# A change to a kernel

A Trainium2 kernel in raw Bass. Each change is traced through the code before it is run; then its result is given, and at the end why.

## The inputs

From the reference program:

~~~python
kernel_name = 'mk_xattn_seq_d2_seqx_r8_d16588'
_drawn_inputs = setup_inputs
def setup_inputs(seed: int=0):
    np.random.seed(seed)
    _w = jnp.asarray
    def _rec_inputs():
        import jax
        import jax.numpy as jnp
        _rk = jax.random.key(seed)
        x = -0.0002928 + 1 * jax.random.normal(jax.random.fold_in(_rk, 1), (8, 100, 128), jnp.float32)
        _lenS = 100 - jax.random.randint(jax.random.fold_in(_rk, 7), (8,), 0, max(1, 100 // 4) + 1, jnp.int32)
        _lenS2 = 1444 - jax.random.randint(jax.random.fold_in(_rk, 8), (8,), 0, max(1, 1444 // 4) + 1, jnp.int32)
        _ctx_1024P = jax.random.normal(jax.random.fold_in(_rk, 11), (8, 16, 128), jnp.float32)
        _ctx_1024c = jax.random.dirichlet(jax.random.fold_in(_rk, 511), 0.3 * jnp.ones((16,), jnp.float32), (8, 1444))
        _ctx_1024t = jnp.einsum('bsk,bkd->bsd', _ctx_1024c, _ctx_1024P)
        _ctx_1024t = _ctx_1024t * jax.lax.rsqrt(jnp.mean(jnp.square(_ctx_1024t)) + 1e-12) * 0.953939
        ctx_1024 = -1.39393e-06 + 0.999914 * (_ctx_1024t + 0.3 * jax.random.normal(jax.random.fold_in(_rk, 611), (8, 1444, 128), jnp.float32))
        return (x, ctx_1024)
    x, ctx_1024 = _rec_inputs()
    def _L0_xattn_setup():
        import jax, jax.numpy as jnp
        import numpy as np
        B, Q, KV = (2, 256, 256)
        D_MODEL = 128
        N_HEADS = 16
        D_KV = 64
        EPS = 1e-06
        key = jax.random.key(seed)
        ks = jax.random.split(key, 7)
        s = 0.02
        return {'hidden_states': jax.random.normal(ks[0], (B, Q, D_MODEL), jnp.float32), 'key_value_states': jax.random.normal(ks[1], (B, KV, D_MODEL), jnp.float32), 'wq': jax.random.normal(ks[2], (D_MODEL, N_HEADS * D_KV), jnp.float32) * s, 'wk': jax.random.normal(ks[3], (D_MODEL, N_HEADS * D_KV), jnp.float32) * s, 'wv': jax.random.normal(ks[4], (D_MODEL, N_HEADS * D_KV), jnp.float32) * s, 'wo': jax.random.normal(ks[5], (N_HEADS * D_KV, D_MODEL), jnp.float32) * s, 'norm_w': jnp.ones((D_MODEL,), jnp.float32)}
    _L0_xattn_all = _L0_xattn_setup()
    _L0_xattn_in = {k: v for k, v in _L0_xattn_all.items() if k in ('wq', 'wk', 'wv', 'wo', 'norm_w')}
    del _L0_xattn_all
    def _L1_xattn_setup():
        import jax, jax.numpy as jnp
        import numpy as np
        B, SR, SF, D = (8, 256, 256, 128)
        key = jax.random.key(seed)
        k1, k2 = jax.random.split(key)
        H_real = jax.random.normal(k1, (B, SR, D), dtype=jnp.float32)
        H_fake = jax.random.normal(k2, (B, SF, D), dtype=jnp.float32)
        return {'H_real': H_real, 'H_fake': H_fake}
    _L1_xattn_all = _L1_xattn_setup()
    _L1_xattn_in = {k: v for k, v in _L1_xattn_all.items() if k in ()}
    del _L1_xattn_all
    return {'x': x, 'ctx_1024': ctx_1024, 'L0_xattn_wq': _L0_xattn_in['wq'], 'L0_xattn_wk': _L0_xattn_in['wk'], 'L0_xattn_wv': _L0_xattn_in['wv'], 'L0_xattn_wo': _L0_xattn_in['wo'], 'L0_xattn_norm_w': _L0_xattn_in['norm_w']}
def setup_inputs(seed=0):
    import zlib
    import numpy as np
    out = dict(_drawn_inputs(seed))
    spreads = {'L0_xattn_norm_w': (1.0, 0.6)}
    factors = {'L0_xattn_wq': 2.854, 'L0_xattn_wk': 2.956}
    for name, (base, spread) in spreads.items():
        noise = np.random.default_rng([zlib.crc32(name.encode()), seed]).standard_normal(out[name].shape)
        drawn = base * np.exp(spread * noise) if base else spread * noise
        out[name] = jnp.asarray(drawn.astype(out[name].dtype))
    for name, factor in factors.items():
        out[name] = (out[name] * factor).astype(out[name].dtype)
    return out
~~~

## The kernel

This version passes the check below. Parts that the changes do not touch are left out, as marked.

~~~python
from contextlib import ExitStack
import concourse.bass as bass
from concourse import mybir
F32 = mybir.dt.float32
F32R = mybir.dt.float32r
ALU = mybir.AluOpType
ACT = mybir.ActivationFunctionType
AX = mybir.AxisListType
EPS = 1e-6
DH = 64
P = 128
def bass_two_cross_attentions(nc, x, ctx_in, wq, wk, wv, wo, norm_w, out):
    B, Q, D = x.shape
    S = ctx_in.shape[1]
    H = wq.shape[1] // DH
    HP = H // 2
    R = H * Q
    TM = 124
# ... lines 19 to 22 left out
    assert D == P and 3 * TAIL <= P and R % 2 == 0 and B % 2 == 0
    LATE = -1
    ITEMS = [0, 1, 2, 3, 4, 5, 6, 7, LATE, 8, 9, 10, 11, 12]
    STEPS = len(ITEMS)
    LATE_AT = ITEMS.index(LATE)
# ... lines 28 to 37 stand in the diff
        return LATE_GROUP if item == LATE else [g for g in range(NG) if item in GROUPS[g]][0]
    def group_col(item):
# ... lines 40 to 56 stand in the diff
        if not (isinstance(value, int) and value <= 0):
            eng.wait_ge(sem, value)
    def head_cols(h):
        at = (h % 2) * HP + h // 2
        return slice(P * at, P * (at + 1))
    scratch = nc.dram_tensor("denominator_rows", [B, NT * TM], F32).ap()
    with ExitStack() as stack:
        def sb(name, shape, dt=F32):
            return stack.enter_context(nc.sbuf_tensor(name, shape, dt))
# ... lines 66 to 72 stand in the diff
        x_T = sb("x_T", [P, B * Q])
        xn_hi = sb("xn_hi", [P, B * Q], F32R)
        xn_lo = sb("xn_lo", [P, B * Q], F32R)
        wqk_hi = sb("wqk_hi", [P, H * D], F32R)
        wqk_lo = sb("wqk_lo", [P, H * D], F32R)
        wvo_hi = sb("wvo_hi", [P, H * D], F32R)
        wvo_lo = sb("wvo_lo", [P, H * D], F32R)
        q_hi = sb("q_hi", [P, R], F32R)
        q_lo = sb("q_lo", [P, R], F32R)
# ... lines 82 to 94 left out
        rinv = sb("rinv", [P, STEPS])
# ... lines 96 to 99 left out
        x1_T = sb("x1_T", [P, Q])
        x1_hi = sb("x1_hi", [P, Q], F32R)
        x1_lo = sb("x1_lo", [P, Q], F32R)
        x1_rows = sb("x1_rows", [P, D])
# ... lines 104 to 119 stand in the diff
        pT_hi = [sb(f"pT_hi{i}", [P, SLOTS, GW], F32R) for i in range(2)]
        pT_lo = [sb(f"pT_lo{i}", [P, FULL, GW], F32R) for i in range(2)]
        def ps(name, banks):
            return stack.enter_context(nc.psum_tensor(name, [P, banks, 512], F32))
        ps_s = ps("ps_s", 4)
# ... lines 125 to 131 stand in the diff
        norm_loaded = sem("norm_loaded")
# ... lines 133 to 138 stand in the diff
        x_newton = sem("x_newton")
        xn_ready = sem("xn_ready")
# ... lines 141 to 146 left out
        x_turned = sem("x_turned")
        xT_copied = sem("xT_copied")
        xn_hi_done = sem("xn_hi_done")
        xn_lo_done = sem("xn_lo_done")
        q0_made = sem("q0_made")
        q0_hi_done = sem("q0_hi_done")
        q0_lo_done = sem("q0_lo_done")
        wvT_turned = sem("wvT_turned")
        wvT_copied = sem("wvT_copied")
        wvo_made = sem("wvo_made")
        wvo_hi_done = sem("wvo_hi_done")
        wvo_lo_done = sem("wvo_lo_done")
# ... lines 159 to 169 left out
        inverted = {k: sem(f"inverted_{k}") for k in kinds}
        pv_done = {k: sem(f"pv_done_{k}") for k in kinds}
        pv_out = {k: sem(f"pv_out_{k}") for k in kinds}
        ctx_turned = sem("ctx_turned")
        ctxT_hi = sem("ctxT_hi")
        ctxT_lo = sem("ctxT_lo")
# ... lines 176 to 178 left out
        tail_masked = sem("tail_masked")
        rinv_stored = sem("rinv_stored")
# ... lines 181 to 186 stand in the diff
        proj_made = sem("proj_made")
        x1_ready = sem("x1_ready")
        x1_hi_done = sem("x1_hi_done")
        x1_split = sem("x1_split")
        x1_turned = sem("x1_turned")
        x1_rows_ready = sem("x1_rows_ready")
        fin_turned = sem("fin_turned")
        fin_ready = sem("fin_ready")
# ... lines 195 to 207 left out
        def score_before(step, c, first, last):
            at = NC * step + c
# ... lines 210 to 221 left out
        TURNS = []
# ... lines 223 to 235 left out
        def turn_before(b, what, s, c, first, last, nxt):
            at = TURNS.index((what, s, c))
            while True:
# ... lines 239 to 245 left out
                if turn_exists(at, first, last, nxt):
                    what2, s2, c2 = TURNS[at]
                    if what2 == "ctx":
                        return ctxT_lo, n(b + 1, NC, c2)
                    k, v = item_event(b, s2, NC, c2)
                    return turned_lo[k], v
        def group_buffer(item, par):
            return (NG * par + group_of(item)) % 2
        def pv_before_group(b, item):
# ... lines 255 to 260 stand in the diff
                body(eng, i * 2 + 1, 1, False, False, True)
                body(eng, i * 2 + 2, 0, False, False, True)
# ... lines 263 to 266 left out
        def _(sp):
            def load_ctx(b):
                main = ctx_in[bass.ds(b, 1), 0:FULL * P, :].rearrange("a (p j) d -> p (a j) d", j=FULL)
                sp.dma_start(ctx_raw[:, 0:FULL, :], main).then_inc(ctx_loaded, 16)
                for k in range(3):
                    sp.dma_start(ctx_raw[k * TAIL:(k + 1) * TAIL, FULL, :],
                                 ctx_in[bass.ds(b, 1), FULL * P:S, :].rearrange("a t d -> (a t) d"))\
                        .then_inc(ctx_loaded, 16)
            sp.dma_start(x_rows[0:Q, :, :], x.rearrange("b q d -> q b d")).then_inc(x_loaded, 16)
# ... lines 276 to 282 stand in the diff
            def carry():
                sp.sem_inc(sp_passed, 1)
            def window(sp, b, par, first, last, nxt):
                if nxt:
                    sp.wait_ge(ctx_turned, n(b, NC, NC - 1))
                    sp.wait_ge(ctx_lo_done, n(b, len(CTX_SPLIT), len(CTX_SPLIT) - 1))
                    sp.wait_ge(stack_steps, n(b, 3, 2))
                    carry()
                    load_ctx(b + 1)
                for g in range(NG):
                    if not last:
                        t0, k = GROUPS[g][0], len(GROUPS[g])
                        s0 = ITEMS.index(t0)
                        cols = slice(TM * t0, TM * (t0 + k))
                        if g == NG - 1 and not first:
                            sp.wait_ge(stored, n(b - 1, 1, 0) * 16)
                            carry()
                        sp.wait_ge(inverted["tile"], n(b, NG, g))
# ... lines 301 to 304 left out
                        sp.wait_ge(rinv_stored, n(b, NG, g) * 16)
# ... lines 306 to 311 left out
                    if g == NG - 2 and not first:
                        sp.wait_ge(fin_ready, n(b - 1, 1, 0))
                        carry()
                        sp.dma_start(out[bass.ds(b - 1, 1), :, :].rearrange("a q d -> (a q) d"),
                                     result[0:Q, :]).then_inc(stored, 16)
            windows(sp, window)
# ... lines 318 to 346 stand in the diff
                carry()
                pool.tensor_copy(c_hi[par][:, lo:top, :], src).then_inc(ctx_hi_done, 1)
                pool.wait_ge(ctx_hi_done, n(b, parts, part))
                pool.tensor_tensor(c_lo[par][:, lo:top, :], src, c_hi[par][:, lo:top, :].bitcast(F32),
                                   ALU.subtract).then_inc(ctx_lo_done, 1)
                if hi == SLOTS:
                    raw = ctx_raw[:, FULL, :]
                    carry()
                    pool.tensor_copy(tail_a[:, :].bitcast(F32R), raw).then_inc(stack_steps, 1)
                    pool.wait_ge(stack_steps, n(b, 3, 0))
                    pool.tensor_tensor(tail_b[:, :], raw, tail_a[:, :], ALU.subtract).then_inc(stack_steps, 1)
                    pool.wait_ge(stack_steps, n(b, 3, 1))
                    carry()
                    pool.tensor_scalar(tail_a[:, :], tail_a[:, :], hi_rows[:, 0:1], None, ALU.mult)\
                        .then_inc(tail_masked, 1)
                    pool.tensor_scalar(tail_b[:, :], tail_b[:, :], lo_rows[:, 0:1], None, ALU.mult)\
                        .then_inc(tail_masked, 1)
                    pool.wait_ge(tail_masked, n(b, 2, 1))
                    pool.tensor_tensor(c_hi[par][:, FULL, :], tail_a[:, :], tail_b[:, :], ALU.add)\
                        .then_inc(stack_steps, 1)
            pool.wait_ge(ctx_loaded, 16 * 4)
            for part in range(len(CTX_SPLIT)):
# ... lines 369 to 374 stand in the diff
                        kind, k = item_event(b, s, NC, NC - 1)
                        pool.wait_ge(exped[kind], k)
                        before = probs_before(s, first, last)
# ... lines 378 to 390 left out
                    for (g, off), at in PV_LAST.items():
# ... lines 392 to 399 left out
                        pool.wait_ge(pv_out["tile"], n(bb, NG, g))
                        if g == 0:
                            need(pool, proj_made, n(bb - 1, 1, 0))
                        carry()
                        pool.tensor_copy(o_hi[:, c0:c0 + w], o_raw[:, 0:w]).then_inc(o_hi_done, 1)
# ... lines 405 to 419 stand in the diff
                                pool.wait_ge(pv_done["late"], n(b - 1, 1, 0))
                        split_ctx(b + 1, 1 - par, part)
            windows(pool, window)
        @block.scalar
        def _(act):
            act.wait_ge(x_meansq, 2)
            act.activation(stats[0:Q, 2, :], stats[0:Q, 1, :], ACT.Sqrt).then_inc(x_root, 1)
            for i in range(2):
                act.wait_ge(wT_turned, i + 1)
                act.activation(wqT[:, 512 * i:512 * (i + 1)], ps_t[:, i, :], ACT.Copy).then_inc(wqT_copied, 1)
# ... lines 430 to 434 left out
            for i in range(2):
                act.wait_ge(x_turned, i + 1)
                act.activation(x_T[:, 400 * i:400 * (i + 1)], ps_t[:, i, 0:400], ACT.Copy).then_inc(xT_copied, 1)
            for i in range(2):
                act.wait_ge(x_turned, i + 3)
                act.activation(xn_hi[:, 400 * i:400 * (i + 1)], (ps_o, ps_m)[i][:, 0, 0:400], ACT.Copy)\
                    .then_inc(xn_hi_done, 1)
            for c, (c0, w) in enumerate(CHUNKS):
                act.wait_ge(ctx_turned, c + 1)
                act.activation(cT_hi[0][:, c0:c0 + w], (ps_t[:, 0], ps_t[:, 1], ps_o[:, 0])[c][:, 0:w], ACT.Copy)\
                    .then_inc(ctxT_hi, 1)
# ... lines 446 to 459 stand in the diff
                    if (prev < 0 and not first) or (prev >= 0 and item_exists(prev, first, last)):
                        item = ITEMS[prev]
                        m, col = rows(item), group_col(item)
                        pb = 1 - par if prev < 0 else par
                        buf = group_buffer(item, pb)
                        bank_par = par
                        wb = b - 1 if prev < 0 else b
                        for c, (j0, nj) in enumerate(TILE_SLOTS):
                            kind, k = item_event(b, prev, NC, c)
                            act.wait_ge(turned[kind], k)
                            if c == 0:
                                need(act, pv_done["tile"], pv_before_group(wb, item) - (2 if last and item == LATE else 0))
                                if group_of(item) == LATE_GROUP + 2:
                                    if isinstance(wb, int) and wb == 0:
                                        pass
                                    else:
                                        act.wait_ge(pv_done["late"], n(wb - 1, 1, 0))
                            bank = turn_bank("item", prev, c, bank_par)
# ... lines 478 to 483 stand in the diff
                        act.wait_ge(maxed[kind], k)
                        before = probs_before(s, first, last)
                        for c, (c0, w) in enumerate(CHUNKS):
# ... lines 487 to 493 left out
                    if s in CTX_T_STEPS and nxt:
                        c = CTX_T_STEPS.index(s)
                        c0, w = CHUNKS[c]
                        act.wait_ge(ctx_turned, n(b + 1, NC, c))
                        if c == 0 and not first:
# ... lines 499 to 507 stand in the diff
        @block.vector
        def _(dve):
            dve.wait_ge(x_loaded, 16)
            dve.tensor_tensor(x_sq[0:Q, :, :], x_rows[0:Q, :, :], x_rows[0:Q, :, :], ALU.mult)\
                .then_inc(x_squared, 1)
            dve.wait_ge(x_squared, 1)
            dve.tensor_reduce(stats[0:Q, 0, :], x_sq[0:Q, :, :], AX.X, ALU.add).then_inc(x_meansq, 1)
# ... lines 515 to 532 left out
            for i in range(B):
                dve.tensor_scalar(xn_rows[0:Q, i, :], x_rows[0:Q, i, :], stats[0:Q, 5, i:i + 1], None,
                                  ALU.mult).then_inc(xn_ready, 1)
            for i in range(2):
                dve.wait_ge(wT_turned, i + 3)
                dve.tensor_copy(wkT[:, 512 * i:512 * (i + 1)], (ps_o, ps_m)[i][:, 0, :]).then_inc(wkT_copied, 1)
            dve.wait_ge(norm_loaded, 16)
            for i in range(4):
                dve.wait_ge(wqk_hi_done, i + 1)
                dve.scalar_tensor_tensor(out=wqk_lo[:, 512 * i:512 * (i + 1)], in0=ps_s[:, i, :],
                                         scalar=norm_col[:, 0:1],
                                         in1=wqk_hi[:, 512 * i:512 * (i + 1)].bitcast(F32),
                                         op0=ALU.mult, op1=ALU.subtract).then_inc(wqk_lo_done, 1)
            def lo_part(dst, src, hi, done):
                dve.tensor_tensor(dst, src, hi.bitcast(F32), ALU.subtract).then_inc(done, 1)
            for i in range(2):
                cols = slice(400 * i, 400 * (i + 1))
                dve.wait_ge(xn_hi_done, i + 1)
                lo_part(xn_lo[:, cols], (ps_o, ps_m)[i][:, 0, 0:400], xn_hi[:, cols], xn_lo_done)
            for c, (c0, w) in enumerate(CHUNKS):
                dve.wait_ge(ctxT_hi, c + 1)
                lo_part(cT_lo[0][:, c0:c0 + w], (ps_t[:, 0], ps_t[:, 1], ps_o[:, 0])[c][:, 0:w],
                        cT_hi[0][:, c0:c0 + w], ctxT_lo)
            for i in range(4):
# ... lines 557 to 566 stand in the diff
                lo, hi = steps[0], steps[-1] + 1
                dve.tensor_reduce(denom[0:m, lo:hi], sums[0:m, lo:hi, :], AX.X, ALU.add)\
                    .then_inc(denom_sum[kind], 1)
                dve.wait_ge(denom_sum[kind], n(b, per, index))
                dve.reciprocal(rinv[0:m, lo:hi], denom[0:m, lo:hi]).then_inc(inverted[kind], 1)
            def group_outputs(g, b, par):
                w = group_width(g)
                dve.wait_ge(pv_done["tile"], n(b, NG, g))
                dve.wait_ge(rinv_row_loaded[g], n(b, 1, 0) * 16)
                need(dve, o_split, n(b, NG, g) - 1)
                dve.tensor_tensor(o_raw[:, 0:w], ps_o[:, 0, 0:w], rinv_row[:, (NG * par + g) % 2, 0:w], ALU.mult)\
                    .then_inc(pv_out["tile"], 1)
            def window(dve, b, par, first, last, nxt):
                for s in range(STEPS):
                    for (g, off), at in PV_LAST.items():
                        if (at + 1) % STEPS != s:
                            continue
                        off2 = off - (1 if at + 1 == STEPS else 0)
                        if (off2 < 0 and first) or (off2 >= 0 and last):
                            continue
                        if g == LATE:
                            dve.wait_ge(pv_done["late"], n(b - 1, 1, 0))
# ... lines 589 to 612 stand in the diff
                    def chunk_maximum(c):
                        if not here:
# ... lines 615 to 627 left out
                    def turned_chunk_lo(c):
                        if not there:
                            return
                        item = ITEMS[prev]
# ... lines 632 to 637 left out
                        bank = turn_bank("item", prev, c, par)
                        lo_part(pT_lo[buf][:, j0:j0 + nj, col:col + m],
                                ps_t[:, bank, 0:nj * m].rearrange("p (j m) -> p j m", m=m),
                                pT_hi[buf][:, j0:j0 + nj, col:col + m], turned_lo[kind])
                    chunk_maximum(0)
                    turned_chunk_lo(0)
                    chunk_maximum(1)
# ... lines 645 to 664 stand in the diff
                            dve.wait_ge(exped[k], v)
                            dve.tensor_reduce(denom[0:Q, prev:prev + 1], sums[0:Q, prev, :], AX.X, ALU.add)\
                                .then_inc(denom_sum["late"], 1)
                            dve.wait_ge(denom_sum["late"], n(b - 1, 1, 0))
                            dve.reciprocal(rinv[0:Q, prev:prev + 1], denom[0:Q, prev:prev + 1])\
                                .then_inc(inverted["late"], 1)
                        else:
                            g = group_of(ITEMS[prev])
                            if ITEMS[prev] == GROUPS[g][-1]:
                                invert(b, [ITEMS.index(t) for t in GROUPS[g]], "tile", NG, g, TM)
            windows(dve, window)
        @block.tensor
        def _(pe):
            def three_pass(dst, a_hi, a_lo, b_hi, b_lo, start=True, stop=True):
# ... lines 679 to 685 stand in the diff
                    for j in range(4):
                        g = 4 * i + j
                        t = pe.transpose(banks[i][:, P * j:P * (j + 1)], src[:, P * g:P * (g + 1)], ident[:, :])
                    t.then_inc(wT_turned, 1)
            for i in range(4):
# ... lines 691 to 693 left out
                for j in range(4):
                    h = 2 * (4 * (i % 2) + j) + i // 2
                    at = slice(DH * (h % 2), DH * (h % 2) + DH)
# ... lines 697 to 703 left out
            for src, banks in ((x_rows, (ps_t[:, 0], ps_t[:, 1])), (xn_rows, (ps_o[:, 0], ps_m[:, 0]))):
                for i in range(2):
# ... lines 706 to 708 left out
                    t.then_inc(x_turned, 1)
# ... lines 710 to 718 left out
            pe.wait_ge(xT_copied, 2)
            turn_ctx(ps_t[:, 0], 0).then_inc(ctx_turned, 1)
            turn_ctx(ps_t[:, 1], 1).then_inc(ctx_turned, 1)
            pe.wait_ge(xn_lo_done, 2)
            turn_ctx(ps_o[:, 0], 2).then_inc(ctx_turned, 1)
            for i in range(4):
                pe.wait_ge(wqk_lo_done, 4)
                for j in range(4):
                    h = 4 * i + j
                    w = head_cols(h)
# ... lines 729 to 752 stand in the diff
                        return
                    item = ITEMS[s]
                    m = rows(item)
                    kind, k = item_event(b, s, NC, c)
                    before = score_before(s, c, first, last)
# ... lines 758 to 762 left out
                    elif c == 0:
                        if s == 0:
                            pe.wait_ge(ctxT_lo, n(b, NC, NC - 1))
                        if not first:
                            pair = min(HP, -(-(TM * item + m) // (2 * Q)))
                            pe.wait_ge(q_lo_done, n(b - 1, HP, pair - 1))
# ... lines 769 to 780 left out
                def turn(s, c):
# ... lines 782 to 786 left out
                    wait_bank("item", s, c)
                    bank = turn_bank("item", s, c, par)
# ... lines 789 to 798 left out
                def passes(g, gb, cp):
# ... lines 800 to 802 left out
                    cols = slice(col, col + w)
# ... lines 804 to 810 left out
                def pv(s):
                    g, off, part, parts = PV_PLAN[s]
                    if (off < 0 and first) or (off >= 0 and last):
                        return
                    bb = b + off
                    par_b = (par + off) % 2
                    kind = "late" if g == LATE else "tile"
                    w, all_ = passes(g, par if g == LATE else par_b, par_b)
# ... lines 819 to 831 stand in the diff
                    lo, hi = len(all_) * part // parts, len(all_) * (part + 1) // parts
                    for i in range(lo, hi):
                        t = pe.matmul(ps_o[:, 0, 0:w], all_[i][0], all_[i][1],
                                      start=(i == 0), stop=(i == len(all_) - 1))
                    if part == parts - 1:
                        t.then_inc(pv_done[kind], 1)
                def misc(s):
                    if s in OUT_HEADS and not first:
                        heads = OUT_HEADS[s]
                        if heads[0] == 0:
                            if nxt:
# ... lines 843 to 848 stand in the diff
                            w, q = head_cols(h), slice(Q * h, Q * (h + 1))
                            t = three_pass(ps_m[:, 0, 0:Q], wvo_hi[:, w], wvo_lo[:, w], o_hi[:, q], o_lo[:, q],
                                           start=(h == 0), stop=(h == H - 1))
                        if heads[-1] == H - 1:
                            t.then_inc(proj_made, 1)
# ... lines 854 to 884 stand in the diff
                    scores(s, 1)
# ... lines 886 to 893 stand in the diff
                            pe.wait_ge(ctx_loaded, n(b + 1, 1, 0) * 64)
                        wait_bank("ctx", s, c)
                        turn_ctx(ps_t[:, turn_bank("ctx", s, c, par)], c).then_inc(ctx_turned, 1)
# ... lines 897 to 916 left out
~~~

## The check

Each version is built for the chip and then run in the instruction-level simulator with its race detector on. The run must end, and the outputs must be finite and agree with the reference within bounds. A version can fail by a data race, a semaphore race, a deadlock, NaN or inf, wrong values, a read of memory that it has not written, or a refusal by the build. The simulator fills memory that was never written with NaN and refuses most reads of bytes that still belong to an earlier tile.

## Change 1, to the kernel above

~~~diff
--- before.py
+++ after.py
@@ -28,10 +28,10 @@
     CHUNKS = [(0, 512), (512, 512), (1024, S - 1024)]
     NC = len(CHUNKS)
     TILE_SLOTS = [(0, 4), (4, 4), (8, 4)]
-    GROUPS = [(0, 1, 2), (3, 4, 5), (6, 7), (8, 9, 10), (11, 12)]
+    GROUPS = [(0, 1), (2, 3), (4, 5), (6, 7), (8,), (9, 10), (11, 12)]
     NG = len(GROUPS)
-    LATE_GROUP, LATE_COL = 2, 2 * TM
-    GW = 3 * TM
+    LATE_GROUP, LATE_COL = 4, TM
+    GW = 2 * TM
     def rows(item):
         return Q if item == LATE else min(TM, R - TM * item)
     def group_of(item):
@@ -40,17 +40,20 @@
         return LATE_COL if item == LATE else TM * GROUPS[group_of(item)].index(item)
     def group_width(g):
         return sum(rows(t) for t in GROUPS[g])
-    PV_PLAN = {0: (3, -1, 1, 2), 1: (4, -1, 0, 3), 2: (4, -1, 1, 3), 3: (4, -1, 2, 3),
-               4: (0, 0, 0, 3), 5: (0, 0, 1, 3), 6: (0, 0, 2, 3),
-               7: (1, 0, 0, 3), 8: (1, 0, 1, 3), 9: (1, 0, 2, 3),
-               10: (LATE, -1, 0, 1), 11: (2, 0, 0, 2), 12: (2, 0, 1, 2), 13: (3, 0, 0, 2)}
+    PV_PLAN = {0: (5, -1, 1, 2), 1: (6, -1, 0, 2), 2: (6, -1, 1, 2),
+               3: (0, 0, 0, 2), 4: (0, 0, 1, 2), 5: (1, 0, 0, 2), 6: (1, 0, 1, 2),
+               7: (2, 0, 0, 2), 8: (2, 0, 1, 2), 9: (3, 0, 0, 2), 10: (3, 0, 1, 2),
+               11: (LATE, -1, 0, 1), 12: (4, 0, 0, 1), 13: (5, 0, 0, 2)}
     PV_LAST = {(g, off): s for s, (g, off, part, parts) in PV_PLAN.items() if part == parts - 1}
-    PAIR_STEPS = [1, 5, 6, 8, 9, 10, 12, 13]
-    OUT_HEADS = {2: range(0, 6), 3: range(6, 12), 4: range(12, 16)}
-    ROW_STEP = 7
-    FIN_STEP = 11
+    PAIR_STEPS = {1: 0, 6: 1, 7: 2, 8: 3, 9: 4, 10: 5, 13: 6}
+    LAST_PAIR_STEP = 0
+    OUT_HEADS = {2: range(0, 5), 3: range(5, 9), 4: range(9, 13), 5: range(13, 16)}
+    OUT_STEP = max(OUT_HEADS)
+    ROW_STEP = 11
+    FIN_STEP = 12
     CTX_T_STEPS = [9, 10, 11]
-    CTX_SPLIT = {11: (0, 3), 12: (3, 6), 13: (6, 12)}
+    CTX_SPLIT = [(0, 4), (4, 8), (8, 12)]
+    CTX_SPLIT_STEPS = {12: 0, 13: 1}
     def n(b, per_batch, index):
         return b * per_batch + index + 1
     def need(eng, sem, value):
@@ -66,7 +69,6 @@
         def sem(name):
             return stack.enter_context(nc.semaphore(name))
         ident = sb("ident", [P, P])
-        ones = sb("ones", [P, 1])
         lo_rows = sb("lo_rows", [P, 1])
         hi_rows = sb("hi_rows", [P, 1])
         norm_col = sb("norm_col", [P, 1])
@@ -104,16 +106,18 @@
         late_T = sb("late_T", [P, Q])
         result = sb("result", [P, D])
         stats = sb("stats", [P, 6, B])
+        wv_sb = sb("wv_sb", [P, H * DH])
+        wo_sb = sb("wo_sb", [P, HP, D])
+        wvT = sb("wvT", [P, HP * D])
+        xb_hi = [sb(f"xb_hi{i}", [P, Q], F32R) for i in range(2)]
+        xb_lo = [sb(f"xb_lo{i}", [P, Q], F32R) for i in range(2)]
         with ExitStack() as early:
             def tmp(name, shape):
                 return early.enter_context(nc.sbuf_tensor(name, shape, F32))
             wq_sb = tmp("wq_sb", [P, H * DH])
             wk_sb = tmp("wk_sb", [P, H * DH])
-            wv_sb = tmp("wv_sb", [P, H * DH])
-            wo_sb = tmp("wo_sb", [P, HP, D])
             wqT = tmp("wqT", [P, HP * D])
             wkT = tmp("wkT", [P, HP * D])
-            wvT = tmp("wvT", [P, HP * D])
             x_rows = tmp("x_rows", [P, B, D])
             x_sq = tmp("x_sq", [P, B, D])
             xn_rows = tmp("xn_rows", [P, B, D])
@@ -125,7 +129,8 @@
         ps_t = ps("ps_t", 2)
         ps_o = ps("ps_o", 1)
         ps_m = ps("ps_m", 1)
-        wvo_bank = [ps_o[:, 0], ps_t[:, 0], ps_t[:, 1], ps_m[:, 0]]
+        WVT_BANKS = [ps_o[:, 0], ps_m[:, 0]]
+        WVO_PLAN = {1: [(0, ps_o[:, 0])], 2: [(1, ps_m[:, 0]), (2, ps_o[:, 0])], 3: [(3, ps_m[:, 0])]}
         x_loaded = sem("x_loaded")
         wqk_loaded = sem("wqk_loaded")
         wvo_loaded = sem("wvo_loaded")
@@ -133,6 +138,8 @@
         ctx_loaded = sem("ctx_loaded")
         consts_begun = sem("consts_begun")
         consts_ready = sem("consts_ready")
+        ident_begun = sem("ident_begun")
+        ident_ready = sem("ident_ready")
         x_squared = sem("x_squared")
         x_meansq = sem("x_meansq")
         x_root = sem("x_root")
@@ -181,6 +188,7 @@
         rinv_row_loaded = [sem(f"rinv_row_loaded{g}") for g in range(NG)]
         o_hi_done = sem("o_hi_done")
         o_split = sem("o_split")
+        xb_ready = sem("xb_ready")
         q_made = sem("q_made")
         q_hi_done = sem("q_hi_done")
         q_lo_done = sem("q_lo_done")
@@ -255,6 +263,10 @@
             return n(b, NG, group_of(item) - 2)
         def batch_of_item(b, step):
             return b - 1 if step < 0 or ITEMS[step] == LATE else b
+        def pair_exists(s, first, last, nxt):
+            return (s in PAIR_STEPS and nxt) or (s == LAST_PAIR_STEP and not first and not last)
+        def pair_at(s):
+            return (PAIR_STEPS[s], 0) if s in PAIR_STEPS else (HP - 1, -1)
         def windows(eng, body):
             body(eng, 0, 0, True, False, True)
             with eng.Fori(0, (B - 2) // 2) as i:
@@ -276,7 +288,7 @@
             sp.dma_start(wq_sb[:, :], wq).then_inc(wqk_loaded, 16)
             sp.dma_start(wk_sb[:, :], wk).then_inc(wqk_loaded, 16)
             sp.dma_start(norm_col[:, :], norm_w.rearrange("(d a) -> d a", a=1)).then_inc(norm_loaded, 16)
-            sp.wait_ge(consts_begun, 3)
+            sp.wait_ge(consts_begun, 1)
             load_ctx(0)
             sp.dma_start(wv_sb[:, :], wv).then_inc(wvo_loaded, 16)
             sp.dma_start(wo_sb[:, :, :], wo.rearrange("(g e) d -> e g d", e=P)).then_inc(wvo_loaded, 16)
@@ -318,29 +330,29 @@
             sp.wait_ge(stored, 16 * B)
         @block.gpsimd
         def _(pool):
-            pool.memset(ident[:, :], 0.0).then_inc(consts_begun, 1)
-            pool.memset(ones[:, :], 1.0).then_inc(consts_begun, 1)
+            pool.memset(ident[:, :], 0.0).then_inc(ident_begun, 1)
+            pool.wait_ge(ident_begun, 1)
+            pool.affine_select(out=ident[:, :], in_=ident[:, :], compare_op=ALU.not_equal, fill=1.0,
+                               base=0, pattern=[[-1, P]], channel_multiplier=1).then_inc(ident_ready, 1)
             pool.memset(ctx_raw[:, FULL, :], 0.0).then_inc(consts_begun, 1)
             pool.memset(lo_rows[:, :], 1.0).then_inc(consts_begun, 1)
             for i in range(2):
                 pool.memset(tails[i][:, :], 0.0).then_inc(consts_begun, 1)
             pool.memset(sums[:, :, :], 1.0).then_inc(consts_begun, 1)
-            pool.wait_ge(consts_begun, 7)
-            pool.affine_select(out=ident[:, :], in_=ident[:, :], compare_op=ALU.not_equal, fill=1.0,
-                               base=0, pattern=[[-1, P]], channel_multiplier=1).then_inc(consts_ready, 1)
+            pool.wait_ge(consts_begun, 5)
             pool.affine_select(out=lo_rows[:, :], in_=lo_rows[:, :], compare_op=ALU.is_ge, fill=0.0,
                                base=-TAIL, pattern=[[0, 1]], channel_multiplier=1).then_inc(consts_ready, 1)
-            pool.wait_ge(consts_ready, 2)
+            pool.wait_ge(consts_ready, 1)
             pool.affine_select(out=lo_rows[:, :], in_=lo_rows[:, :], compare_op=ALU.is_ge, fill=0.0,
                                base=2 * TAIL - 1, pattern=[[0, 1]], channel_multiplier=-1).then_inc(consts_ready, 1)
-            pool.wait_ge(consts_ready, 3)
+            pool.wait_ge(consts_ready, 2)
             pool.tensor_scalar(hi_rows[:, :], lo_rows[:, :], -1.0, 1.0, ALU.mult, ALU.add)\
                 .then_inc(consts_ready, 1)
-            pool.wait_ge(consts_ready, 4)
+            pool.wait_ge(consts_ready, 3)
             def carry():
                 pool.sem_inc(pool_passed, 1)
             def split_ctx(b, par, part):
-                lo, hi = list(CTX_SPLIT.values())[part]
+                lo, hi = CTX_SPLIT[part]
                 top = min(hi, FULL)
                 parts = len(CTX_SPLIT)
                 src = ctx_raw[:, lo:top, :]
@@ -369,6 +381,8 @@
                 split_ctx(0, 0, part)
             def window(pool, b, par, first, last, nxt):
                 for s in range(STEPS):
+                    if s == 0 and not first and not last:
+                        split_ctx(b, par, 2)
                     if item_exists(s, first, last):
                         item = ITEMS[s]
                         m = rows(item)
@@ -405,15 +419,19 @@
                         pool.wait_ge(o_hi_done, n(bb, NG, g))
                         pool.tensor_tensor(o_lo[:, c0:c0 + w], o_raw[:, 0:w],
                                            o_hi[:, c0:c0 + w].bitcast(F32), ALU.subtract).then_inc(o_split, 1)
-                    if s == max(OUT_HEADS) + 1 and not first:
+                    if s == OUT_STEP and not first:
                         pool.wait_ge(x1_ready, n(b - 1, 1, 0))
                         carry()
                         pool.tensor_copy(x1_hi[:, :], x1_T[:, :]).then_inc(x1_hi_done, 1)
                         pool.wait_ge(x1_hi_done, n(b - 1, 1, 0))
                         pool.tensor_tensor(x1_lo[:, :], x1_T[:, :], x1_hi[:, :].bitcast(F32),
                                            ALU.subtract).then_inc(x1_split, 1)
-                    if s in CTX_SPLIT and nxt:
-                        part = list(CTX_SPLIT).index(s)
+                    if s == 0 and nxt:
+                        cols = bass.ds((b + 1) * Q, Q)
+                        pool.tensor_copy(xb_hi[1 - par][:, :], xn_hi[:, cols]).then_inc(xb_ready, 1)
+                        pool.tensor_copy(xb_lo[1 - par][:, :], xn_lo[:, cols]).then_inc(xb_ready, 1)
+                    if s in CTX_SPLIT_STEPS and nxt:
+                        part = CTX_SPLIT_STEPS[s]
                         if part == 0:
                             pool.wait_ge(ctx_loaded, n(b + 1, 1, 0) * 64)
                             if not first:
@@ -446,14 +464,8 @@
             for i in range(4):
                 act.wait_ge(q0_made, i + 1)
                 act.activation(q_hi[:, 400 * i:400 * (i + 1)], ps_s[:, i, 0:400], ACT.Copy).then_inc(q0_hi_done, 1)
-            for i in range(2):
-                act.wait_ge(wvT_turned, i + 1)
-                act.activation(wvT[:, 512 * i:512 * (i + 1)], (ps_t[:, 1], ps_m[:, 0])[i], ACT.Copy)\
-                    .then_inc(wvT_copied, 1)
-            for i in range(4):
-                act.wait_ge(wvo_made, i + 1)
-                act.activation(wvo_hi[:, 512 * i:512 * (i + 1)], wvo_bank[i], ACT.Copy).then_inc(wvo_hi_done, 1)
-            act.wait_ge(wvo_made, 4)
+            act.wait_ge(x_turned, 4)
+            act.wait_ge(consts_ready, 3)
             def window(act, b, par, first, last, nxt):
                 for s in range(STEPS):
                     prev = s - 1
@@ -478,6 +490,11 @@
                             act.activation(pT_hi[buf][:, j0:j0 + nj, col:col + m],
                                            ps_t[:, bank, 0:nj * m].rearrange("p (j m) -> p j m", m=m),
                                            ACT.Copy).then_inc(turned_hi[kind], 1)
+                    if first and s == 0:
+                        for i in range(2):
+                            act.wait_ge(wvT_turned, i + 1)
+                            act.activation(wvT[:, 512 * i:512 * (i + 1)], WVT_BANKS[i], ACT.Copy)\
+                                .then_inc(wvT_copied, 1)
                     if item_exists(s, first, last):
                         m = rows(ITEMS[s])
                         kind, k = item_event(b, s)
@@ -499,9 +516,14 @@
                             act.wait_ge(scored["late"], n(b - 1, NC, NC - 1))
                         act.activation(cT_hi[1 - par][:, c0:c0 + w],
                                        ps_t[:, turn_bank("ctx", s, c, par), 0:w], ACT.Copy).then_inc(ctxT_hi, 1)
-                    if s in PAIR_STEPS and nxt:
-                        j = PAIR_STEPS.index(s)
-                        act.wait_ge(q_made, n(b, HP, j))
+                    if first and s in WVO_PLAN:
+                        for i, bank in WVO_PLAN[s]:
+                            act.wait_ge(wvo_made, i + 1)
+                            act.activation(wvo_hi[:, 512 * i:512 * (i + 1)], bank, ACT.Copy)\
+                                .then_inc(wvo_hi_done, 1)
+                    if pair_exists(s, first, last, nxt):
+                        j, off = pair_at(s)
+                        act.wait_ge(q_made, n(b + off, HP, j))
                         act.activation(q_hi[:, 2 * Q * j:2 * Q * (j + 1)], ps_m[:, 0, 0:2 * Q], ACT.Copy)\
                             .then_inc(q_hi_done, 1)
             windows(act, window)
@@ -557,10 +579,6 @@
                 cols = slice(400 * i, 400 * (i + 1))
                 dve.wait_ge(q0_hi_done, i + 1)
                 lo_part(q_lo[:, cols], ps_s[:, i, 0:400], q_hi[:, cols], q0_lo_done)
-            for i in range(4):
-                cols = slice(512 * i, 512 * (i + 1))
-                dve.wait_ge(wvo_hi_done, i + 1)
-                lo_part(wvo_lo[:, cols], wvo_bank[i], wvo_hi[:, cols], wvo_lo_done)
             def invert(b, steps, kind, per, index, m):
                 k, v = item_event(b, steps[-1], NC, NC - 1)
                 dve.wait_ge(exped[k], v)
@@ -589,24 +607,6 @@
                             dve.tensor_copy(late_T[:, :], ps_o[:, 0, 0:Q]).then_inc(pv_out["late"], 1)
                         else:
                             group_outputs(g, b + off2, (par + off2) % 2)
-                    if s == max(OUT_HEADS) + 1 and not first:
-                        dve.wait_ge(proj_made, n(b - 1, 1, 0))
-                        dve.wait_ge(xT_copied, 2)
-                        dve.tensor_tensor(x1_T[:, :], ps_m[:, 0, 0:Q], x_T[:, bass.ds((b - 1) * Q, Q)],
-                                          ALU.add).then_inc(x1_ready, 1)
-                    if s == ROW_STEP + 1 and not first:
-                        dve.wait_ge(x1_turned, n(b - 1, 1, 0))
-                        if last:
-                            dve.wait_ge(fin_ready, n(b - 2, 1, 0))
-                        dve.tensor_copy(x1_rows[0:Q, :], ps_m[0:Q, 0, 0:D]).then_inc(x1_rows_ready, 1)
-                    if s == FIN_STEP + 1 and not first:
-                        dve.wait_ge(fin_turned, n(b - 1, 1, 0))
-                        dve.wait_ge(inverted["late"], n(b - 1, 1, 0))
-                        dve.wait_ge(x1_rows_ready, n(b - 1, 1, 0))
-                        dve.scalar_tensor_tensor(out=result[0:Q, :], in0=ps_m[0:Q, 0, 0:D],
-                                                 scalar=rinv[0:Q, LATE_AT:LATE_AT + 1],
-                                                 in1=x1_rows[0:Q, :], op0=ALU.mult, op1=ALU.add)\
-                            .then_inc(fin_ready, 1)
                     here = item_exists(s, first, last)
                     prev = s - 1
                     there = (prev < 0 and not first) or (prev >= 0 and item_exists(prev, first, last))
@@ -645,20 +645,43 @@
                     chunk_maximum(2)
                     turned_chunk_lo(1)
                     turned_chunk_lo(2)
+                    if first and s in WVO_PLAN:
+                        for i, bank in WVO_PLAN[s]:
+                            cols = slice(512 * i, 512 * (i + 1))
+                            dve.wait_ge(wvo_hi_done, i + 1)
+                            lo_part(wvo_lo[:, cols], bank, wvo_hi[:, cols], wvo_lo_done)
+                    if pair_exists(s, first, last, nxt):
+                        j, off = pair_at(s)
+                        cols = slice(2 * Q * j, 2 * Q * (j + 1))
+                        dve.wait_ge(q_hi_done, n(b + off, HP, j))
+                        lo_part(q_lo[:, cols], ps_m[:, 0, 0:2 * Q], q_hi[:, cols], q_lo_done)
+                    if s == OUT_STEP and not first:
+                        dve.wait_ge(proj_made, n(b - 1, 1, 0))
+                        dve.wait_ge(xT_copied, 2)
+                        dve.tensor_tensor(x1_T[:, :], ps_m[:, 0, 0:Q], x_T[:, bass.ds((b - 1) * Q, Q)],
+                                          ALU.add).then_inc(x1_ready, 1)
+                    if s == ROW_STEP and not first:
+                        dve.wait_ge(x1_turned, n(b - 1, 1, 0))
+                        if last:
+                            dve.wait_ge(fin_ready, n(b - 2, 1, 0))
+                        dve.tensor_copy(x1_rows[0:Q, :], ps_m[0:Q, 0, 0:D]).then_inc(x1_rows_ready, 1)
+                    if s == FIN_STEP and not first:
+                        dve.wait_ge(fin_turned, n(b - 1, 1, 0))
+                        dve.wait_ge(inverted["late"], n(b - 1, 1, 0))
+                        dve.wait_ge(x1_rows_ready, n(b - 1, 1, 0))
+                        dve.scalar_tensor_tensor(out=result[0:Q, :], in0=ps_m[0:Q, 0, 0:D],
+                                                 scalar=rinv[0:Q, LATE_AT:LATE_AT + 1],
+                                                 in1=x1_rows[0:Q, :], op0=ALU.mult, op1=ALU.add)\
+                            .then_inc(fin_ready, 1)
                     if s in CTX_T_STEPS and nxt:
                         c = CTX_T_STEPS.index(s)
                         c0, w = CHUNKS[c]
                         dve.wait_ge(ctxT_hi, n(b + 1, NC, c))
                         lo_part(cT_lo[1 - par][:, c0:c0 + w], ps_t[:, turn_bank("ctx", s, c, par), 0:w],
                                 cT_hi[1 - par][:, c0:c0 + w], ctxT_lo)
-                    if s in PAIR_STEPS and nxt:
-                        j = PAIR_STEPS.index(s)
-                        cols = slice(2 * Q * j, 2 * Q * (j + 1))
-                        dve.wait_ge(q_hi_done, n(b, HP, j))
-                        lo_part(q_lo[:, cols], ps_m[:, 0, 0:2 * Q], q_hi[:, cols], q_lo_done)
                     if prev < 0:
                         if not first:
-                            invert(b - 1, [12, 13], "tile", NG, 4, TM)
+                            invert(b - 1, [12, 13], "tile", NG, NG - 1, TM)
                     elif there:
                         if ITEMS[prev] == LATE:
                             k, v = item_event(b, prev, NC, NC - 1)
@@ -679,7 +702,7 @@
                 pe.matmul(dst, a_hi, b_hi, start=start, stop=False)
                 pe.matmul(dst, a_hi, b_lo, start=False, stop=False)
                 return pe.matmul(dst, a_lo, b_hi, start=False, stop=stop)
-            pe.wait_ge(consts_ready, 4)
+            pe.wait_ge(ident_ready, 1)
             pe.wait_ge(wqk_loaded, 32)
             for src, banks in ((wq_sb, (ps_t[:, 0], ps_t[:, 1])), (wk_sb, (ps_o[:, 0], ps_m[:, 0]))):
                 for i in range(2):
@@ -729,24 +752,19 @@
                     t = three_pass(ps_s[:, i, Q * j:Q * (j + 1)], wqk_hi[:, w], wqk_lo[:, w],
                                    xn_hi[:, 0:Q], xn_lo[:, 0:Q])
                 t.then_inc(q0_made, 1)
-            pe.wait_ge(wvo_loaded, 32)
-            pe.wait_ge(ctxT_lo, 2)
-            for i, bank in enumerate((ps_t[:, 1], ps_m[:, 0])):
+            pe.wait_ge(q0_lo_done, 4)
+            def turn_wv(i):
                 for j in range(4):
                     g = 4 * i + j
-                    t = pe.transpose(bank[:, P * j:P * (j + 1)], wv_sb[:, P * g:P * (g + 1)], ident[:, :])
+                    t = pe.transpose(WVT_BANKS[i][:, P * j:P * (j + 1)], wv_sb[:, P * g:P * (g + 1)], ident[:, :])
                 t.then_inc(wvT_turned, 1)
-            pe.wait_ge(ctxT_lo, 3)
-            pe.wait_ge(wvT_copied, 2)
-            for i in range(4):
+            def make_wvo(i, bank):
                 for j in range(4):
                     h = 2 * (4 * (i % 2) + j) + i // 2
                     at = slice(DH * (h % 2), DH * (h % 2) + DH)
-                    t = pe.matmul(wvo_bank[i][:, P * j:P * (j + 1)], wvT[at, P * (h // 2):P * (h // 2) + P],
+                    t = pe.matmul(bank[:, P * j:P * (j + 1)], wvT[at, P * (h // 2):P * (h // 2) + P],
                                   wo_sb[at, h // 2, :], start=True, stop=True)
                 t.then_inc(wvo_made, 1)
-            pe.wait_ge(q0_lo_done, 4)
-            pe.wait_ge(wvo_lo_done, 4)
             def window(pe, b, par, first, last, nxt):
                 def scores(s, c):
                     if not item_exists(s, first, last):
@@ -819,13 +837,15 @@
                     if part == 0:
                         if g == LATE:
                             pe.wait_ge(turned_lo["late"], n(bb, NC, NC - 1))
-                            pe.wait_ge(pv_out["tile"], n(b, NG, 1) if not last else n(b - 1, NG, 4))
+                            pe.wait_ge(pv_out["tile"], n(b, NG, LATE_GROUP - 1) if not last else n(b - 1, NG, NG - 1))
                         else:
                             pe.wait_ge(turned_lo["tile"], n(bb, NT * NC, GROUPS[g][-1] * NC + NC - 1))
-                            if g == 2 and not first:
+                            if g == LATE_GROUP and not first:
                                 pe.wait_ge(pv_out["late"], n(b - 1, 1, 0))
                             else:
                                 need(pe, pv_out["tile"], n(bb, NG, g) - 1)
+                            if g == 0 and first:
+                                pe.wait_ge(wvo_lo_done, 3)
                             if g == 0:
                                 pe.wait_ge(ctx_lo_done, n(bb, len(CTX_SPLIT), len(CTX_SPLIT) - 1))
                                 pe.wait_ge(stack_steps, n(bb, 3, 2))
@@ -843,6 +863,8 @@
                                 pe.wait_ge(q_lo_done, n(b, HP, 0))
                             elif not last:
                                 pe.wait_ge(q_lo_done, n(b - 1, HP, HP - 1))
+                            if isinstance(b, int) or par == 1:
+                                pe.wait_ge(wvo_lo_done, 4)
                         group = NG - 1 if heads[-1] == H - 1 else NG - 2
                         pe.wait_ge(o_split, n(b - 1, NG, group))
                         for h in heads:
@@ -854,31 +876,49 @@
                     if s == ROW_STEP and not first:
                         pe.wait_ge(x1_ready, n(b - 1, 1, 0))
                         if nxt:
-                            pe.wait_ge(q_lo_done, n(b, HP, 2))
+                            pe.wait_ge(q_lo_done, n(b, HP, 5))
                         pe.transpose(ps_m[0:Q, 0, 0:D], x1_T[:, :], ident[:, :]).then_inc(x1_turned, 1)
                     if s == FIN_STEP and not first:
                         pe.wait_ge(pv_out["late"], n(b - 1, 1, 0))
-                        if nxt:
+                        pe.wait_ge(x1_rows_ready, n(b - 1, 1, 0))
+                        pe.transpose(ps_m[0:Q, 0, 0:D], late_T[:, :], ident[:, :]).then_inc(fin_turned, 1)
+                    if pair_exists(s, first, last, nxt):
+                        j, off = pair_at(s)
+                        if first and j == 0:
+                            pe.wait_ge(wvT_copied, 2)
+                        elif first and j == 1:
+                            pe.wait_ge(wvo_lo_done, 4)
+                        elif first and j == 6:
                             pe.wait_ge(q_lo_done, n(b, HP, 5))
-                        else:
-                            pe.wait_ge(x1_rows_ready, n(b - 1, 1, 0))
-                        pe.transpose(ps_m[0:Q, 0, 0:D], late_T[:, :], ident[:, :]).then_inc(fin_turned, 1)
-                    if s in PAIR_STEPS and nxt:
-                        j = PAIR_STEPS.index(s)
-                        if not first and j == 1:
+                        elif j == 1:
                             pe.wait_ge(x1_ready, n(b - 1, 1, 0))
-                        elif not first and j == 3:
-                            pe.wait_ge(x1_rows_ready, n(b - 1, 1, 0))
-                        elif not first and j == 6:
+                        elif j == 6:
                             pe.wait_ge(fin_ready, n(b - 1, 1, 0))
                         else:
-                            need(pe, q_lo_done, n(b, HP, j) - 1)
+                            need(pe, q_lo_done, n(b + off, HP, j) - 1)
+                        xp = 1 - par if off == 0 else par
+                        if j == 0:
+                            pe.wait_ge(xb_ready, n(b, 2, 1))
                         for i in range(2):
                             w = head_cols(2 * j + i)
-                            xc = bass.ds((b + 1) * Q, Q)
                             t = three_pass(ps_m[:, 0, Q * i:Q * (i + 1)], wqk_hi[:, w], wqk_lo[:, w],
-                                           xn_hi[:, xc], xn_lo[:, xc])
+                                           xb_hi[xp][:, :], xb_lo[xp][:, :])
                         t.then_inc(q_made, 1)
+                    if first and s == 0:
+                        pe.wait_ge(wvo_loaded, 32)
+                        pe.wait_ge(ctxT_lo, 3)
+                        turn_wv(0)
+                        pe.wait_ge(xn_lo_done, 2)
+                        turn_wv(1)
+                    if first and s in WVO_PLAN:
+                        for i, bank in WVO_PLAN[s]:
+                            if i == 0:
+                                pe.wait_ge(wvT_copied, 2)
+                            elif i == 1:
+                                pe.wait_ge(q_lo_done, 1)
+                            else:
+                                pe.wait_ge(wvo_lo_done, i - 1)
+                            make_wvo(i, bank)
                 for s in range(STEPS):
                     scores(s, 0)
                     turn(s - 1, 0)
@@ -886,8 +926,8 @@
                     turn(s - 1, 1)
                     scores(s, 2)
                     turn(s - 1, 2)
+                    misc(s)
                     pv(s)
-                    misc(s)
                     if s in CTX_T_STEPS and nxt:
                         c = CTX_T_STEPS.index(s)
                         if c == 0:
~~~

### Trace

1. The diff, in order.
- GROUPS goes from five to seven; LATE_GROUP 2→4, LATE_COL=TM, GW=2*TM (pT_hi/pT_lo).
- PV_PLAN, PAIR_STEPS (now a dict), LAST_PAIR_STEP, OUT_HEADS, ROW_STEP/FIN_STEP and CTX_SPLIT are redrawn.
- `ones` goes; wv_sb, wo_sb, wvT become persistent; xb_hi/xb_lo are new.
- WVT_BANKS and WVO_PLAN use ps_o and ps_m; semaphores ident_begun, ident_ready, xb_ready are new.
- pair_exists/pair_at are new; the sp waits consts_begun 1.
- Pool: constants reordered, split_ctx part 2 at step 0, xb copies at step 0, x1 split at OUT_STEP.
- Act: the wvT/wvo copies move into window 0; pair event moved.
- Dve: wvo low parts, x1, rows and fin move to the step's end; the last invert uses NG-1.
- Pe: waits ident_ready; turn_wv/make_wvo move into window 0; late PV and group waits renumbered; misc precedes pv.

2. Constants. With `ident` separate, consts_begun gets ctx_raw tail, lo_rows, two tails, sums = 5; `pool.wait_ge(consts_begun, 5)` matches. The ctx_raw tail memset is the first of the five and the sp waits for 1. Does 1 name that memset? Pool instructions may let cores run on, but each later memset completes on all cores only after a core's in-order share of the earlier one, so the first increment is the ctx_raw one. consts_ready takes three increments and is waited to 3. Closed.

3. Window 0, ps_o and ps_m. Step 0: turn_wv(0) into ps_o after `pe.wait_ge(ctxT_lo, 3)`, turn_wv(1) into ps_m after xn_lo_done 2. Step 1: pair 0 into ps_m after wvT_copied 2, then make_wvo(0) into ps_o. Act copies wvo 0 and then pair 0; it needs both, and Pe issues both. Step 2: wvo 1 into ps_m after q_lo_done 1, wvo 2 into ps_o after wvo_lo_done 1. Step 3: wvo 3 into ps_m after wvo_lo_done 2. pv(3) into ps_o has `pe.wait_ge(wvo_lo_done, 3)`; pair 1 at step 6 waits for 4. Each bank is free at each write.

4. Are the wv/wo operands still there? They were moved out of `early`, so pT cannot lie over them; `pe.wait_ge(wvo_loaded, 32)` precedes turn_wv. For x_rows and xn_rows, act now has `act.wait_ge(x_turned, 4)` before its first window write.

5. q columns. Pair j writes 200j..200j+199. Pair 0 at step 1: item 1 (124..247) is scored in step 1 before misc. Pair 4 (800..999) at step 9: item 8 (992..1115) is scored at step 9, before misc. Pair 6 (1200..1399) at 13: item 11 is scored at 12. Pair 7 runs at step 0 of the next window; item 11 needs it (1488/200→8 pairs) and waits q_lo_done n(b-1,8,7). Act waits for q_made on the later matmul, and matmuls complete in program order, so the old readers are done.

6. xb buffers. Pool writes xb[1-par] at step 0 of window b after exped of item 0, whose scores follow window b-1's pair 7 on Pe. Pair 7 reads xb[par] in window b. Pair 0 waits xb_ready n(b,2,1)=2b+2, met by both copies. Disjoint.

7. ps_m, middle window: pair 7 (0), pair 0 (1), heads 2..5 (wait q_lo_done n(b,8,0)), x1 add, pair 1 at 6 (x1_ready), pairs to 10, row at 11 (q_lo_done index 5), fin at 12 (x1_rows_ready), pair 6 at 13 (fin_ready). Chain complete.

8. Context split. Part 0 at step 12 waits pv_done["late"] n(b-1,1,0), which Pe gives at pv(11). Part 2 at the next step 0 follows on the pool; group 0's PV at step 3 waits ctx_lo_done n(b,3,2)=3b+3. The sp waits for that before reloading ctx_raw; pool reaches it in the same window's step 0 without needing the reload. No cycle.

9. pT buffers with NG=7: group g of batch b is in (7·par+g)%2. The late item goes into group 4's buffer, columns 124..223, turned at step 9. Group 2 has the same buffer, PV at 7 and 8. The guard is `need(act, pv_done["tile"], pv_before_group(wb, item) - (2 if last and item == LATE else 0))`, with `return n(b, NG, group_of(item) - 2)`. Middle window: n(b,7,2)=7b+3, which is group 2's PV of batch b, done at step 8. Met.

10. Does that wait hold in the last window? The `- 2` lies outside every hunk. The last window handles batch b-1 leftovers, stores `out[b-1]`, and the sp ends on `stored, 16 * B`, so b=B=8 there. `wb = b - 1 if prev < 0 else b` gives 8 at prev=8. The value is n(8,7,2)-2 = 56+2+1-2 = 57.

11. How many increments does pv_done["tile"] get? PV_PLAN ends each of groups 0..6 once per batch: steps 4, 6, 8, 10, 12, and 0 and 2 of the next window. `if (off < 0 and first) or (off >= 0 and last)` leaves only groups 5 and 6 of batch 7 in the last window. Total 8·7 = 56. The old numbers: n(8,5,0)-2 = 39 of 40, batch 7's group 3, which shared the buffer. Now 57 is beyond 56 and can never be reached.

12. What stalls behind it? Act at step 9 of the last window blocks; turned_hi and turned_lo of the late item never arrive, pv(11) on Pe waits `turned_lo["late"]`, then fin_turned, fin_ready and the last store never come, so the sp waits for `stored` 128 for ever. The late item must exist in that window: its `last and item == LATE` case and pv(11) with off -1 are for it. The body of item_exists is left out.

13. Remaining: late PV in the last window waits pv_out["tile"] n(7,7,6)=56, reachable. LATE_GROUP+2=6 exists and guards the late columns. Heads 13..15 at step 5 wait for group 6; heads 0..12 end at column 1300, under group 5's 1364. The sp lines for rinv_row are left out.

14. Weighing: no earlier race or bad value was found in the printed lines. The 57-of-56 wait is certain on every schedule, in the last window. The forecast is a hang: act waits for a count that no instruction supplies.

Verdict before the run: it deadlocks (chance of passing: 4 in 100).

### Result

The version deadlocked.

~~~text
DeadlockException: Deadlock detected!
simulate(): machine quiescent with 23 timeline(s) still parked — deadlock:
  core 0 I-2636: parked on SemWait { wait: SyncWait { sync_type: semaphore, id: 154, ant_name: Some("pv_done_tile"), wait_mode: sem_ge_imm, wait_value: Some(57), wait_reg: None }, receive_overhead_ns: 8 }
  core 0 I-4188: parked on SemWait { wait: SyncWait { sync_type: semaphore, id: 147, ant_name: Some("turned_hi_late"), wait_mode: sem_ge_imm, wait_value: Some(22), wait_reg: None }, receive_overhead_ns: 7 }
  core 0 I-496: parked on SemWait { wait: SyncWait { sync_type: semaphore, id: 186, ant_name: Some("fin_ready"), wait_mode: sem_ge_imm, wait_value: Some(8), wait_reg: None }, receive_overhead_ns: 0 }
  core 0 I-8079: parked on SemWait { wait: SyncWait { sync_type: semaphore, id: 149, ant_name: Some("turned_lo_late"), wait_mode: sem_ge_imm, wait_value: Some(22), wait_reg: None }, receive_overhead_ns: 29 }
[cut]
~~~

## Trying a fix

Step 11 found it: `pv_done_tile` is parked on 57, the act wait for the late item in the last window. `turned_hi_late` and `turned_lo_late` at 22 and `fin_ready` at 8 stall behind it. The list is cut. The constant 2 was the old LATE_GROUP; 55 is needed.

~~~diff
--- before.py
+++ after.py
@@ -481,5 +481,6 @@
                             act.wait_ge(turned[kind], k)
                             if c == 0:
-                                need(act, pv_done["tile"], pv_before_group(wb, item) - (2 if last and item == LATE else 0))
+                                need(act, pv_done["tile"],
+                                     pv_before_group(wb, item) - (LATE_GROUP if last and item == LATE else 0))
                                 if group_of(item) == LATE_GROUP + 2:
                                     if isinstance(wb, int) and wb == 0:
~~~

The wait becomes n(8,7,2)-4 = 55, which group 5 of batch 7 supplies at step 0 of the last window. That group last used buffer 0, into which the late item now goes, so the wait still guards the overwrite; group 6 lies in buffer 1. No memory is added. The risk is a fault in the last window's tail that the hang hid, perhaps in a left-out line, but the printed chain to `fin_ready` closes. Chance of passing: 88 in 100.

The patched version passed the check.

The run confirms that the wait for 55 ends and that the last window finishes; the patched version was not run on a chip. The patch cures the fault: batch 7's group 5 is the last user of buffer 0 before the late item, and the wait still covers it. No order is added beyond that use, and nothing of the change is given up. No other printed wait shows the same slip.

## Why change 1 failed

The rule, from the code, is that a wait above the semaphore's total never ends. A chip would hang too, since nothing else raises the count; the Trainium skill's page "Debugging Trainium Hangs" lists unsatisfiable semaphore waits as a cause.

Before the change the constant was right: n(8,5,0) - 2 = 39 = n(7,5,3), batch 7's group 3, which shared the late item's buffer.

The trace in hindsight. The forecast before the change was right, and by the real cause. Steps 10 and 11 decided it: both hold on a recount.

Step 12 is false where it says "the sp waits for `stored` 128 for ever": the parked wait is on fin_ready, the sp's printed wait before the last store, so the wait for 128 is not reached. Step 12 also puts Pe's stall at pv(11), whose wait is n(7,3,2) = 24; the parked value is 22, likely the unprinted bank wait of the late item's third turn.

The doubt in step 12 over item_exists, whose body is left out, is settled: the late item runs in the last window. The pass of the patched version bears out the remaining closings only in the simulator.

To carry over. When a change alters the number of groups or the late item's group, recompute every wait that carries a literal offset, in the last window too, against the semaphore's total and against the group that last used the same buffer.
